# A change to a kernel

A Trainium2 kernel in raw Bass. Each change is traced through the code before it is run; then its result is given, and at the end why.

## The inputs

From the reference program:

~~~python
kernel_name = 'mk_adaln_ffn_d1_seqx_r8_26a2a9'
~~~

The reference program's inputs, by name, type and shape:

~~~text
x: float32 [32, 32, 256]
itok_B_0_7: int32 [32]
L0_cond_Wg: float32 [256, 1024]
L0_cond_Wu: float32 [256, 1024]
L0_cond_Wd: float32 [1024, 256]
L0_cond_Ag: float32 [8, 256, 16]
L0_cond_Bg: float32 [8, 16, 1024]
L0_cond_Au: float32 [8, 256, 16]
L0_cond_Bu: float32 [8, 16, 1024]
L0_cond_Ad: float32 [8, 1024, 16]
L0_cond_Bd: float32 [8, 16, 256]
L0_ffn_ln_w: float32 [256]
L0_ffn_ff_ln_w: float32 [256]
L0_ffn_wq: float32 [256, 2048]
L0_ffn_wk: float32 [256, 512]
L0_ffn_wv: float32 [256, 512]
L0_ffn_wo: float32 [2048, 256]
L0_ffn_wg: float32 [256, 16]
L0_ffn_w1: float32 [16, 256, 256]
L0_ffn_w3: float32 [16, 256, 256]
L0_ffn_w2: float32 [16, 256, 256]
~~~

## The kernel

This version passes the check below. Parts that the changes do not touch are left out, as marked.

~~~python
from contextlib import ExitStack
import numpy as np
import concourse.bass as bass
from concourse import mybir
ALU = mybir.AluOpType
ACT = mybir.ActivationFunctionType
F32 = mybir.dt.float32
F32R = mybir.dt.float32r
I32 = mybir.dt.int32
U32 = mybir.dt.uint32
AX = mybir.AxisListType
P = 128
SEQ = 32
D = 256
KD = D // P
T = 1024
NT = T // P
SPT = P // SEQ
GROUP = 512
# ... lines 20 to 25 stand in the diff
RANK = 16
HEADS, KVH, HD = 32, 8, 64
QPK = HEADS // KVH
KVP = KVH // 2
QKC = (HEADS + KVH) * HD // GROUP
NE, TOPK = 16, 4
EPS = 1e-5
SCALE = 1.0 / 8.0
WG, WU, BG, BU, WD, AD, MCOLS = 0, 256, 512, 640, 768, 1024, 1152
AG, AU, BD, HCOLS = 0, 256, 512, 768
QCHUNKS = (HEADS + 2 * KVH) * HD // GROUP
OCHUNKS = 4
ECOLS = 3 * KD * D
C_COS, C_SIN, C_MASK, C_LN, C_FF, C_EXP, C_EPS, CCOLS = 0, 64, 128, 384, 386, 388, 389, 390
def build(nc, x, seq_adapter, cond_head, cond_w, qkv_w, wo_w, gate_w, expert_w, norms, consts, out):
    with ExitStack() as ctx:
        cursor = [nc.sbuf_base + 31 & ~31]
        def sb(name, shape, dt=F32):
            size = 4 * int(np.prod(shape[1:]))
            t = nc.alloc_sbuf_tensor_at(name, shape, dt, offset=cursor[0])
            cursor[0] += size + 31 & ~31
            assert cursor[0] <= nc.sbuf_usable_end, (name, cursor[0], nc.sbuf_usable_end)
            return t
        def pair(name, shape):
            return sb(name + "_hi", shape, F32R), sb(name + "_lo", shape, F32R)
        def sem(name):
            return ctx.enter_context(nc.semaphore(name))
# ... lines 53 to 58 left out
        seq_ids = sb("seq_ids", [P, NT * SPT], I32)
        part_id = sb("part_id", [P, 1], I32)
        part_f = sb("part_f", [P, 1])
        row_off = sb("row_off", [P, NT * SPT])
        below = sb("below", [P, NT * SPT])
        amask = sb("amask", [P, NT * SPT])
        meansq1 = sb("meansq1", [P, NT])
        shifted1 = sb("shifted1", [P, NT])
        rstd1 = sb("rstd1", [P, NT])
# ... lines 68 to 73 stand in the diff
        overlay = cursor[0]
        x_rows = sb("x_rows", [P, TPG, D])
        head_hi, head_lo = pair("head", [P, HCOLS])
        cw_hi, cw_lo = pair("cw", [P, MH, MCOLS])
# ... lines 78 to 89 left out
        wo_hi, wo_lo = pair("wo", [P, KVP * QPK, D])
        h2T_hi, h2T_lo = pair("h2T", [P, KD, T])
        kT_blk = sb("kT_blk", [P, KVP, SPT, 2, 2, SEQ], F32R)
        v_blk_hi, v_blk_lo = pair("v_blk", [P, KVH, SPT, HD])
# ... lines 94 to 104 left out
        after = cursor[0]
# ... lines 106 to 108 left out
        zmax = sb("zmax", [P, KVH * SPT])
        zsum = sb("zsum", [P, KVH * SPT])
        zinv = sb("zinv", [P, KVP, 2, SPT])
        oT_hi, oT_lo = pair("oT", [P, KVP * QPK, P])
# ... lines 113 to 119 left out
        wtok = sb("wtok", [P, NT, NE])
        wT = sb("wT", [P, P])
        logit = sb("logit", [P, NT, NE])
        top8 = sb("top8", [P, NT, 8])
        topi = sb("topi", [P, NT, 8], U32)
        topi_f = sb("topi_f", [P, NT, TOPK])
        tope = sb("tope", [P, NT, TOPK])
# ... lines 127 to 134 stand in the diff
        mgated = sb("mgated", [P, 2, GROUP])
        mact = sb("mact", [P, 2, GROUP])
        mact_hi, mact_lo = pair("mactp", [P, 2, GROUP])
        assert cursor[0] <= end_of_attention
        w_dram = nc.dram_tensor("moe_weights", (NE, NT, P), F32, kind="Internal").ap()
        ringA = ps("ringA", [P, 2, GROUP])
        ringT = ps("ringT", [P, 2, GROUP])
        wide = ps("wide", [P, 4, GROUP])
        gu = [(ringA[:, 0, :], ringA[:, 1, :]), (ringT[:, 0, :], ringT[:, 1, :])]
# ... lines 144 to 150 left out
        NCH = 1 + MH + QCHUNKS + OCHUNKS + 1
        hi_in = [sem(f"hi_in{i}") for i in range(NCH)]
        lo_done = sem("lo_done")
# ... lines 154 to 163 left out
        c_full = sem("c_full")
# ... lines 165 to 170 left out
        h2T_hi_done, h2T_lo_done = sem("h2T_hi_done"), sem("h2T_lo_done")
        qk_full, qk_read, qk_roped = sem("qk_full"), sem("qk_read"), sem("qk_roped")
        kT_zero, blocks_zero, v_spread = sem("kT_zero"), sem("blocks_zero"), sem("v_spread")
        v_full, v_hi_done, v_lo_done = sem("v_full"), sem("v_hi_done"), sem("v_lo_done")
# ... lines 175 to 178 left out
        o_full, o_normed = sem("o_full"), sem("o_normed")
        oT_full, oT_hi_done, oT_lo_done = sem("oT_full"), sem("oT_hi_done"), sem("oT_lo_done")
        y_full, x1_done = sem("y_full"), sem("x1_done")
# ... lines 182 to 188 stand in the diff
        ew_lo_done = sem("ew_lo_done")
        ew_hi_in = [sem(f"ew_hi_in{i}") for i in range(2)]
        wbc_in = [sem(f"wbc_in{i}") for i in range(2)]
# ... lines 192 to 203 left out
        FIRST_WO = len(chunks)
        per = KVP * QPK // OCHUNKS
        chunks += [(wo_w[:, c * per:(c + 1) * per, :].rearrange("p k n -> p (k n)"),
                    wo_hi[:, c * per:(c + 1) * per, :].rearrange("p k n -> p (k n)"),
                    wo_lo[:, c * per:(c + 1) * per, :].rearrange("p k n -> p (k n)"))
                   for c in range(OCHUNKS)]
        chunks += [(gate_w, wg_hi[:, :, :].rearrange("p k n -> p (k n)"),
                    wg_lo[:, :, :].rearrange("p k n -> p (k n)"))]
        assert len(chunks) == NCH
        def wait(eng, semaphore, value):
            if isinstance(value, int) and value <= 0:
                return
            eng.wait_ge(semaphore, value)
        def xT_bank(g, k):
            return gu[0][k] if g == 0 else wide[:, 3, :]
        def xa_bank(g, i):
            return gu[1][i] if g == 0 else wide[:, 3, :]
# ... lines 221 to 227 stand in the diff
                         ringT[:, c % 2, :].rearrange("p (g s q) -> p g s q", g=QPK, s=SPT))]
            bank = ringT[:, 0, :].rearrange("p (a s k) -> p a s k", a=KVP, s=SPT)
            rows = [slice(j * HD, (j + 1) * HD) for j in range(2)]
            return [(kT_blk[row, :, :, part, j, :], bank[row, :, :, :]) for j, row in enumerate(rows)]
        def o_turned(a, oT):
            return (oT[:, a * QPK:(a + 1) * QPK, :].rearrange("p g (s q) -> p g s q", s=SPT),
                    ringT[:, a % 2, :].rearrange("p (s g q) -> p g s q", s=SPT, g=QPK))
        def lo_part(lo, full, hi):
            return dict(out=lo, in0=full, in1=hi.bitcast(F32), op=ALU.subtract)
        block = ctx.enter_context(nc.Block())
        @block.sync
        def _(sp):
            def raw(n, src, cols):
                wait(sp, lo_done, n - 1)
# ... lines 242 to 253 left out
            def spread_v(t):
                sp.wait_ge(v_lo_done, t + 1)
# ... lines 256 to 260 left out
            sp.wait_ge(blocks_zero, 2)
# ... lines 262 to 276 left out
            with sp.Fori(1, NE // 2) as i:
# ... lines 278 to 290 left out
        def _(pool):
            def load_hi(n):
                pool.dma_start(chunks[n][1], chunks[n][0]).then_inc(hi_in[n], 16)
            for n in range(FIRST_QKV):
# ... lines 295 to 300 stand in the diff
                    pool.wait_ge(ident_zero, 1)
                    pool.affine_select(out=ident[:, :], in_=ident[:, :], compare_op=ALU.not_equal, fill=1.0,
                                       base=0, pattern=[[-1, P]], channel_multiplier=1).then_inc(ident_done, 1)
            def split(n):
# ... lines 305 to 307 left out
                pool.wait_ge(lo_done, n)
                pool.tensor_tensor(**lo_part(lo, staging[:, n % 2, 0:hi.shape[-1]], hi)).then_inc(lo_done, 1)
            for n in range(2, FIRST_WO):
                split(n)
                if n - 2 + FIRST_QKV < FIRST_WO:
                    load_hi(n - 2 + FIRST_QKV)
            load_hi(NCH - 1)
            def row_scales(g):
                cols = slice(g * TPG, (g + 1) * TPG)
                pool.wait_ge(meansq1_done, TPG * (g + 1))
                pool.tensor_scalar(shifted1[:, cols], meansq1[:, cols], EPS, None, ALU.add).then_inc(shifted1_done, 1)
                pool.wait_ge(shifted1_done, g + 1)
                pool.tensor_tensor(rstd1[:, cols], shifted1[:, cols],
                                   cst[:, C_EXP:C_EXP + 1].broadcast_to([P, TPG]), ALU.pow).then_inc(rstd1_done, 1)
# ... lines 322 to 324 left out
            def attention_rows(t):
                wait(pool, kl_full, t)
                pool.tensor_tensor(hrow[:, 1, :], resid[:, t, :], rstd1[:, bass.ds(t, 1)].broadcast_to([P, D]),
                                   ALU.mult).then_inc(h_ready, 1)
            def rope_add(t, c):
# ... lines 330 to 334 left out
                for f in range(2):
                    last = pool.tensor_tensor(rot[:, :, f, :], cos[:, :, f, :], sin[:, :, 1 - f, :], ALU.add)
                last.then_inc(qk_roped, 1)
            def shift(t):
                pool.wait_ge(zmax_done, t + 1)
                zv = z[:, :, :, :].rearrange("p a n k -> p (a n) k")
                pool.tensor_tensor(zv, zv, zmax[:, :].unsqueeze(2).broadcast_to([P, KVH * SPT, SEQ]),
                                   ALU.subtract).then_inc(z_shifted, 1)
            def moe_rows(t):
                pool.wait_ge(meansq2_done, t + 1)
                pool.tensor_tensor(shifted2[:, :], meansq2[:, :], cst[:, C_EPS:C_EPS + 1], ALU.add).then_inc(shifted2_done, 1)
                pool.wait_ge(shifted2_done, t + 1)
                pool.tensor_tensor(rstd2[:, :], shifted2[:, :], cst[:, C_EXP:C_EXP + 1], ALU.pow).then_inc(rstd2_done, 1)
                pool.wait_ge(rstd2_done, t + 1)
                if not (isinstance(t, int) and t == 0):
                    pool.wait_ge(kl_full, t + 4)
                pool.tensor_tensor(hrow[:, 0, :], resid[:, t, :], rstd2[:, 0:1].broadcast_to([P, D]),
                                   ALU.mult).then_inc(h2_ready, 1)
            attention_rows(0)
            attention_rows(1)
            rope_add(0, 0)
# ... lines 356 to 368 stand in the diff
                    attention_rows(t + 2)
                if moe:
                    moe_rows(t - 2)
# ... lines 372 to 375 left out
            attend(0, moe=False)
            for n in range(FIRST_WO, NCH):
                split(n)
            attend(1, moe=False)
            attend(2)
            with pool.Fori(3, NT - 2) as t:
# ... lines 382 to 390 stand in the diff
                               ).then_inc(ew_hi_in[b], 16)
            def expert_lo(e, b, i):
                pool.wait_ge(ew_hi_in[b], 16 * (i + 1))
                pool.wait_ge(ew_raw_in[b], 16 * (i + 1))
                pool.tensor_tensor(**lo_part(ew_lo[:, b, :], ew_raw[:, b, :], ew_hi[:, b, :])).then_inc(ew_lo_done, 1)
# ... lines 396 to 408 stand in the diff
            experts(NE // 2 - 1, last=True)
        @block.scalar
        def _(act_e):
# ... lines 412 to 431 left out
            def rows_out(g):
                act_e.wait_ge(c_full, g + 1)
# ... lines 434 to 439 left out
            def kl_hi(moe, attn):
                if moe is not None:
                    for k in range(KD):
                        last = copy(h2T_hi[:, k, bass.ds(moe * P, P)], kl_bank(moe)[:, k * P:(k + 1) * P],
                                    cst[:, C_FF + k:C_FF + k + 1])
                    last.then_inc(h2T_hi_done, 1)
                if attn is not None:
                    for k in range(KD):
                        last = copy(hT_hi[:, k, :], attn_bank(attn)[:, k * P:(k + 1) * P],
                                    cst[:, C_LN + k:C_LN + k + 1])
                    last.then_inc(hT_hi_done, 1)
            def v_part(t):
                act_e.wait_ge(v_full, t + 1)
                wait(act_e, zsum_done, t)
                wait(act_e, v_spread, 16 * 2 * SPT * t)
                copy(v_hi[:, :], ringA[:, 1, :]).then_inc(v_hi_done, 1)
            def residual_square(t):
                act_e.wait_ge(x1_done, t + 1)
                wait(act_e, shifted2_done, t)
                act_e.wait_ge(meansq1_done, NT) if isinstance(t, int) and t == 0 else wait(act_e, meansq2_done, t)
                act_e.activation(hrow[:, 0, :], resid[:, t, :], ACT.Square, scale=D ** -0.5,
                                 accum_out=meansq2[:, :]).then_inc(meansq2_done, 1)
            def turned_hi(t):
                for c in range(QKC):
                    act_e.wait_ge(qkT_full, QKC * t + c + 1)
                    for dst, src in turned(c, 0, qT_hi):
                        last = copy(dst, src)
                    last.then_inc(qkT_hi_done, 1)
            def outputs_hi(t, a):
                act_e.wait_ge(oT_full, KVP * t + a + 1)
                copy(*o_turned(a, oT_hi)).then_inc(oT_hi_done, 1)
            def attend(t, before=True, attn=True, moe=True, rows=True):
# ... lines 472 to 478 left out
                act_e.activation(zv, zv, ACT.Exp).then_inc(prob_done, 1)
# ... lines 480 to 482 left out
                for j in range(2):
                    act_e.wait_ge(pT_full, 2 * t + j + 1)
                    copy(pT_hi[:, j * 4:(j + 1) * 4, :].rearrange("p a n -> p (a n)"), ringT[:, j, :]).then_inc(pT_hi_done, 1)
# ... lines 486 to 517 left out
            attend(0, before=False, moe=False)
            attend(1, moe=False)
# ... lines 520 to 522 left out
            attend(NT - 2, rows=False)
            attend(NT - 1, attn=False, rows=False)
            residual_square(NT - 2)
            for a in range(KVP):
# ... lines 527 to 538 stand in the diff
                for b in range(2):
                    for s in range(4):
                        step = i * 8 + (4 * b + s)
                        act_e.wait_ge(m_full, step + 1)
                        wait(act_e, m_gated, step - 1)
                        act_e.activation(msilu[:, s % 2, :], gu[1 - s % 2][0], ACT.Silu).then_inc(m_silu, 1)
                        act_e.wait_ge(m_act, step + 1)
                        wait(act_e, m_used, step - 1)
                        copy(mact_hi[:, s % 2, :], mact[:, s % 2, :]).then_inc(m_hi, 1)
            experts(0)
            with act_e.Fori(1, NE // 2) as i:
                experts(i)
        @block.vector
        def _(dve):
            def first_split(n):
# ... lines 554 to 556 left out
                dve.tensor_tensor(**lo_part(lo, staging[:, n, 0:hi.shape[-1]], hi)).then_inc(lo_done, 1)
# ... lines 558 to 567 left out
            dve.tensor_scalar(row_off[:, :], seq_ids[:, :], -float(RANK), part_f[:, 0:1], ALU.mult, ALU.add).then_inc(mask_done, 1)
            dve.wait_ge(mask_done, 2)
            dve.tensor_scalar(below[:, :], row_off[:, :], RANK - 0.5, None, ALU.is_le).then_inc(mask_done, 1)
            dve.wait_ge(mask_done, 3)
# ... lines 572 to 577 stand in the diff
                return dve.tensor_tensor(dst.rearrange("p (s n) -> p s n", n=SEQ), src.rearrange("p (s n) -> p s n", n=SEQ),
                                         picked, ALU.mult)
            def xa_mask(g, i):
                dve.wait_ge(xa_full, 2 * g + i + 1)
# ... lines 582 to 585 left out
            def down_a(g):
                dve.wait_ge(act_used, MH * (g + 1))
                wait(dve, meansq1_done, TPG * g)
                masked(xa[:, 1, :], g, wide[:, 2, :]).then_inc(da_masked, 1)
                dve.wait_ge(da_hi_done, g + 1)
                dve.tensor_tensor(**lo_part(da_lo[:, :], xa[:, 1, :], da_hi[:, :])).then_inc(da_lo_done, 1)
            def hidden(s):
                dve.wait_ge(silu_done, s + 1)
                dve.tensor_tensor(act[:, s % 2, :], silu_g[:, s % 2, :], gu[s % 2][1], ALU.mult).then_inc(act_done, 1)
                dve.wait_ge(act_hi_done, s + 1)
                dve.tensor_tensor(**lo_part(act_lo[:, s % 2, :], act[:, s % 2, :], act_hi[:, s % 2, :])).then_inc(act_lo_done, 1)
            def kl_lo(moe, attn):
                if moe is not None:
                    for k in range(KD):
                        last = dve.scalar_tensor_tensor(
                            out=h2T_lo[:, k, bass.ds(moe * P, P)], in0=kl_bank(moe)[:, k * P:(k + 1) * P],
                            scalar=cst[:, C_FF + k:C_FF + k + 1], in1=h2T_hi[:, k, bass.ds(moe * P, P)].bitcast(F32),
                            op0=ALU.mult, op1=ALU.subtract)
                    last.then_inc(h2T_lo_done, 1)
                if attn is not None:
                    for k in range(KD):
                        last = dve.scalar_tensor_tensor(
                            out=hT_lo[:, k, :], in0=attn_bank(attn)[:, k * P:(k + 1) * P],
                            scalar=cst[:, C_LN + k:C_LN + k + 1], in1=hT_hi[:, k, :].bitcast(F32),
                            op0=ALU.mult, op1=ALU.subtract)
                    last.then_inc(hT_lo_done, 1)
            def rope_products(t, c):
                dve.wait_ge(qk_full, QKC * t + c + 1)
                wait(dve, qk_roped, QKC * t + c - 1)
                heads = GROUP // HD
                src = ringA[:, c % 2, :].rearrange("p (h d) -> p h d", d=HD)
                for dst, col in ((qc, C_COS), (qs, C_SIN)):
# ... lines 618 to 625 stand in the diff
            def residual(t):
                dve.wait_ge(y_full, t + 1)
                dve.tensor_tensor(resid[:, t, :], ringA[:, 0, 0:D], resid[:, t, :], ALU.add).then_inc(x1_done, 1)
            for i in range(2):
# ... lines 630 to 632 left out
            for s in range(MH * NG):
# ... lines 634 to 643 left out
                    dve.wait_ge(hT_hi_done, 1)
                    kl_lo(None, 0)
            rope_products(0, 0)
# ... lines 647 to 653 stand in the diff
                    dve.wait_ge(qkT_hi_done, QKC * t + c + 1)
                    for (hi, src), (lo, _src) in zip(turned(c, 0, qT_hi), turned(c, 1, qT_lo)):
                        last = dve.tensor_tensor(**lo_part(lo, src, hi))
                    last.then_inc(qkT_lo_done, 1)
            def rows_low(moe, attn):
                if moe is not None:
                    dve.wait_ge(h2T_hi_done, moe + 1)
                if attn is not None:
                    dve.wait_ge(hT_hi_done, attn + 1)
                kl_lo(moe, attn)
            def outputs_low(t, a):
                dve.wait_ge(oT_hi_done, KVP * t + a + 1)
                dve.tensor_tensor(**lo_part(o_turned(a, oT_lo)[0], o_turned(a, oT_hi)[1], o_turned(a, oT_hi)[0])
                                  ).then_inc(oT_lo_done, 1)
            def probs_low(t, j):
                dve.wait_ge(pT_hi_done, 2 * t + j + 1)
                half = slice(j * 4, (j + 1) * 4)
                dve.tensor_tensor(**lo_part(pT_lo[:, half, :].rearrange("p a n -> p (a n)"), ringT[:, j, :],
                                            pT_hi[:, half, :].rearrange("p a n -> p (a n)"))).then_inc(pT_lo_done, 1)
            def mask_scores(t):
                dve.wait_ge(s_full, t + 1)
                dve.wait_ge(v_spread, 16 * 2 * SPT * (t + 1))
                mask = cst[:, C_MASK:C_MASK + 2 * P].unsqueeze(1).broadcast_to([P, KVP, 2 * P])
                zv = z[:, :, :, :].rearrange("p a n k -> p a (n k)")
                for part, more in ((0, mask), (1, zv)):
# ... lines 679 to 681 left out
                    dve.scalar_tensor_tensor(out=zv, in0=src, scalar=SCALE, in1=more,
                                             op0=ALU.mult, op1=ALU.add).then_inc(z_masked, 1)
                dve.wait_ge(z_masked, 2 * t + 2)
                dve.tensor_reduce(zmax[:, :], z[:, :, :, :].rearrange("p a n k -> p (a n) k"), AX.X, ALU.max).then_inc(zmax_done, 1)
            def sums(t):
                dve.wait_ge(prob_done, t + 1)
                dve.tensor_reduce(zsum[:, :], z[:, :, :, :].rearrange("p a n k -> p (a n) k"), AX.X, ALU.add).then_inc(zsum_done, 1)
                dve.wait_ge(zsum_done, t + 1)
                dve.reciprocal(zinv[:, :, :, :].rearrange("p a j s -> p (a j s)"), zsum[:, :]).then_inc(zinv_done, 1)
            def norm(t):
                dve.wait_ge(o_full, t + 1)
                dve.wait_ge(zinv_done, t + 1)
                for a in range(KVP):
                    inv = zinv[:, a, :, :].unsqueeze(3).broadcast_to([P, 2, SPT, HD])
                    dve.tensor_tensor(o_rows[:, :, a, :].rearrange("p s (j d) -> p j s d", j=2),
                                      wide[:, a, :].rearrange("p (j s d) -> p j s d", j=2, s=SPT), inv, ALU.mult).then_inc(o_normed, 1)
            def attend(t, before=True, attn=True, moe=True, rows=True):
# ... lines 699 to 722 left out
                if rows or moe:
                    rows_low(t - 2 if moe else None, t + 2 if rows else None)
                if before:
                    residual(t - 1)
# ... lines 727 to 733 stand in the diff
            with dve.Fori(3, NT - 2) as t:
                attend(t)
            attend(NT - 2, rows=False)
# ... lines 737 to 778 stand in the diff
                        step = i * 8 + (4 * b + s)
                        dve.wait_ge(m_silu, step + 1)
                        if s == 0:
                            dve.wait_ge(wbc_in[b], (i + 1) * 16)
                        n = s // 2
                        dve.tensor_tensor(mgated[:, s % 2, :], msilu[:, s % 2, :], wbc[:, b, n * GROUP:(n + 1) * GROUP],
                                          ALU.mult).then_inc(m_gated, 1)
                        dve.wait_ge(m_gated, step + 1)
                        dve.tensor_tensor(mact[:, s % 2, :], mgated[:, s % 2, :], gu[1 - s % 2][1], ALU.mult).then_inc(m_act, 1)
                        dve.wait_ge(m_hi, step + 1)
                        dve.tensor_tensor(**lo_part(mact_lo[:, s % 2, :], mact[:, s % 2, :], mact_hi[:, s % 2, :])).then_inc(m_lo, 1)
            experts(0)
            with dve.Fori(1, NE // 2) as i:
# ... lines 792 to 794 left out
            for h in range(4):
                dve.tensor_tensor(resid[:, 2 * h:2 * h + 2, :].rearrange("p t d -> p (t d)"), wide[:, h, :],
                                  x_fin[:, 2 * h:2 * h + 2, :].rearrange("p t d -> p (t d)"), ALU.add).then_inc(out_rows, 1)
        @block.tensor
        def _(pe):
            def product(out, st, mv, first, last):
                terms = ((st[0], mv[0]), (st[0], mv[1]), (st[1], mv[0]))
                for i, (a, b) in enumerate(terms):
                    mm = pe.matmul(out, a, b, start=first and i == 0, stop=last and i == 2, skip_group_check=True)
                return mm
            def turn_x(g, k):
# ... lines 806 to 808 left out
                for i in range(TPG):
                    mm = pe.transpose(xT_bank(g, k)[:, i * P:(i + 1) * P], x_rows[:, i, k * P:(k + 1) * P], ident[:, :])
                mm.then_inc(xT_full, 1)
            def x_adapters(g, i):
                pe.wait_ge(xT_lo_done, KD * (g + 1))
                pe.wait_ge(lo_done, 1)
                if g > 0 and i > 0:
                    pe.wait_ge(xa_masked, 2 * g + i)
                for k in range(KD):
                    c = (AG, AU)[i] + k * P
                    mm = product(xa_bank(g, i), (head_hi[:, c:c + P], head_lo[:, c:c + P]),
                                 (xT[g][0][:, k, :], xT[g][1][:, k, :]), k == 0, k == KD - 1)
                mm.then_inc(xa_full, 1)
            def gate_up(s):
                g, m = s // MH, s % MH
                pe.wait_ge(lo_done, 2 + m)
# ... lines 825 to 833 left out
                for i, c in enumerate((BG, BU)):
                    pe.wait_ge(xa_lo_done, 2 * g + i + 1)
                    mm = product(gu[m % 2][i], (cw_hi[:, m, c:c + P], cw_lo[:, m, c:c + P]),
                                 (xa_parts[g][0][:, i, :], xa_parts[g][1][:, i, :]), False, True)
                mm.then_inc(pair_full, 1)
            def down(s):
# ... lines 840 to 843 left out
                for i in range(TPG):
                    tok = slice(i * P, (i + 1) * P)
                    product(wide[:, i // 2, (i % 2) * D:(i % 2 + 1) * D], (act_hi[:, h, tok], act_lo[:, h, tok]),
                            (cw_hi[:, m, WD:WD + D], cw_lo[:, m, WD:WD + D]), m == 0 and i % 2 == 0, False)
                mm = product(wide[:, 2, :], (cw_hi[:, m, AD:AD + P], cw_lo[:, m, AD:AD + P]),
                             (act_hi[:, h, :], act_lo[:, h, :]), m == 0, m == MH - 1)
                mm.then_inc(act_used, 1)
            def down_b(g):
                pe.wait_ge(da_lo_done, g + 1)
                for i in range(TPG):
                    tok = slice(i * P, (i + 1) * P)
                    mm = product(wide[:, i // 2, (i % 2) * D:(i % 2 + 1) * D], (da_hi[:, tok], da_lo[:, tok]),
                                 (head_hi[:, BD:BD + D], head_lo[:, BD:BD + D]), False, i % 2 == 1)
                mm.then_inc(c_full, 1)
            def rows_turned(moe, attn):
                if moe is not None:
                    pe.wait_ge(h2_ready, moe + 1)
                    for k in range(KD):
                        mm = pe.transpose(kl_bank(moe)[:, k * P:(k + 1) * P], hrow[:, 0, k * P:(k + 1) * P], ident[:, :])
                if attn is not None:
                    pe.wait_ge(h_ready, attn + 1)
                    for k in range(KD):
                        mm = pe.transpose(attn_bank(attn)[:, k * P:(k + 1) * P], hrow[:, 1, k * P:(k + 1) * P], ident[:, :])
                mm.then_inc(kl_full, 1)
            def project(t, c):
                if isinstance(t, int) and t == 0:
                    pe.wait_ge(lo_done, FIRST_QKV + c + 1)
                if c == 0:
                    pe.wait_ge(hT_lo_done, t + 1)
                    wait(pe, x1_done, t - 2)
                    if isinstance(t, int) and t == 0:
                        pe.wait_ge(act_done, MH * NG - 1)
                elif c == 1:
                    wait(pe, v_lo_done, t)
                else:
                    pe.wait_ge(qk_read, QKC * t + c - 1)
                for k in range(KD):
                    mm = product(ringA[:, c % 2, :], (hT_hi[:, k, :], hT_lo[:, k, :]),
                                 (qkvw_hi[:, c, k, :], qkvw_lo[:, c, k, :]), k == 0, k == KD - 1)
                mm.then_inc(qk_full if c < QKC else v_full, 1)
            def turn_qk(t, c):
                pe.wait_ge(qk_roped, QKC * t + c + 1)
                if isinstance(t, int) and t == 0 and c == 0:
                    pe.wait_ge(act_done, MH * NG)
# ... lines 888 to 891 left out
                for n in range(GROUP // P):
                    mm = pe.transpose(ringT[:, c % 2, n * P:(n + 1) * P], qr[:, c, n * P:(n + 1) * P], ident[:, :])
                mm.then_inc(qkT_full, 1)
            def scores(t):
                if isinstance(t, int) and t == 0:
                    pe.wait_ge(meansq1_done, NT)
                wait(pe, o_normed, KVP * t)
                for a in range(KVP):
                    pe.wait_ge(qkT_lo_done, QKC * t + a + 2)
                    bank = wide[:, a, :].rearrange("p (x s k) -> p x s k", x=4, s=SPT)
                    for s in range(SPT):
                        k_ = kT_blk[:, a, s, :, :, :].rearrange("p x j k -> p (x j k)")
                        for i, qT in enumerate((qT_hi, qT_lo)):
                            mm = pe.matmul(bank[:, :, s, :], qT[:, a, s, :], k_, start=i == 0, stop=i == 1, skip_group_check=True)
                mm.then_inc(s_full, 1)
            def turn_p(t, j, before):
                if j == 0:
                    pe.wait_ge(prob_done, t + 1)
                if before:
                    pe.wait_ge(oT_lo_done, KVP * (t - 1) + 3 + j)
# ... lines 912 to 915 left out
                for a in range(KVP):
                    n = j * 4 + a
                    rows = z[:, n // 2, (n % 2) * SPT:(n % 2 + 1) * SPT, :].rearrange("p s k -> p (s k)")
                    mm = pe.transpose(ringT[:, j, a * P:(a + 1) * P], rows, ident[:, :])
                mm.then_inc(pT_full, 1)
            def heads_out(t):
                pe.wait_ge(v_lo_done, t + 1)
                pe.wait_ge(v_spread, 16 * 2 * SPT * (t + 1))
                for h in range(KVH):
# ... lines 925 to 927 left out
                    mm = product(wide[:, h // 2, (h % 2) * D:(h % 2 + 1) * D], (pT_hi[:, h, :], pT_lo[:, h, :]), v_, True, True)
                mm.then_inc(o_full, 1)
            def turn_o(t, a):
                pe.wait_ge(o_normed, KVP * t + a + 1)
                if a < 2 and isinstance(t, int) and t == NT - 1:
                    pe.wait_ge(*((pT_lo_done, 2 * NT) if a == 0 else (h2T_lo_done, NT - 2)))
                elif a == 0:
                    pe.wait_ge(qkT_lo_done, QKC * (t + 2))
                elif a == 1:
                    if not isinstance(t, int) or t + 2 < NT:
                        pe.wait_ge(hT_lo_done, t + 3)
                    if isinstance(t, int):
                        wait(pe, h2T_lo_done, t - 1)
                else:
                    pe.wait_ge(oT_lo_done, KVP * t + a - 1)
                for s in range(SPT):
                    mm = pe.transpose(ringT[:, a % 2, s * P:(s + 1) * P], o_rows[:, s, a, :], ident[:, :])
                mm.then_inc(oT_full, 1)
            def attention_out(t, part, attn=True):
                if part == 0:
                    pe.wait_ge(oT_lo_done, KVP * (t + 1))
                    if isinstance(t, int) and t == 0:
                        pe.wait_ge(lo_done, FIRST_WO + OCHUNKS)
                    if attn:
                        pe.wait_ge(qk_read, QKC * (t + 3))
                    else:
                        pe.wait_ge(x1_done, t)
                for n in range(part * QPK, (part + 1) * QPK):
                    mm = product(ringA[:, 0, 0:D], (oT_hi[:, n, :], oT_lo[:, n, :]), (wo_hi[:, n, :], wo_lo[:, n, :]),
                                 n == 0, n == KVP * QPK - 1)
                if part == KVP - 1:
                    mm.then_inc(y_full, 1)
# ... lines 960 to 964 left out
            for s in range(MH * NG):
# ... lines 966 to 977 left out
                elif s == ROWS_STEP:
                    rows_turned(None, 0)
            project(0, 0)
            down(MH * NG - 1)
            project(0, 1)
            down_b(1)
            for c in range(2, QCHUNKS):
                project(0, c)
            for c in range(QKC):
# ... lines 987 to 992 stand in the diff
                    project(t + 1, 0)
                if before:
                    turn_o(t - 1, 0)
                    turn_o(t - 1, 1)
                if attn:
                    project(t + 1, 1)
                if before:
                    turn_o(t - 1, 2)
                if attn:
                    project(t + 1, 2)
                if before:
# ... lines 1004 to 1009 stand in the diff
                    project(t + 1, 4)
                heads_out(t)
                if attn:
                    project(t + 1, QKC)
                for c in range(QKC):
                    if before and c < KVP - 1:
                        attention_out(t - 1, c, attn)
# ... lines 1017 to 1020 left out
                elif moe:
                    pe.wait_ge(pT_lo_done, 2 * (t + 1))
                if rows or moe:
                    rows_turned(t - 2 if moe else None, t + 2 if rows else None)
                if before:
                    attention_out(t - 1, KVP - 1, attn)
            attend(0, before=False, moe=False)
            attend(1, moe=False)
            attend(2)
            with pe.Fori(3, NT - 2) as t:
# ... lines 1031 to 1056 stand in the diff
                        tok = slice(n * GROUP, (n + 1) * GROUP)
                        mm = product(gu[1 - j][i], (ew_hi[:, b, c:c + P], ew_lo[:, b, c:c + P]),
                                     (h2T_hi[:, k, tok], h2T_lo[:, k, tok]), k == 0, k == KD - 1)
                mm.then_inc(m_full, 1)
            def down_e(e, b, n, j, last=False):
                pe.wait_ge(m_lo, e * 4 + (2 * n + j + 1))
                c = (2 * KD + j) * D
                for i in range(TPG):
                    tile = n * TPG + i
                    tok = slice(i * P, (i + 1) * P)
                    mm = product(wide[:, tile // 2, (tile % 2) * D:(tile % 2 + 1) * D], (mact_hi[:, j, tok], mact_lo[:, j, tok]),
                                 (ew_hi[:, b, c:c + D], ew_lo[:, b, c:c + D]), False, last)
                mm.then_inc(m_used, 1)
            def seed(tiles):
# ... lines 1071 to 1086 stand in the diff
                        b2, n2, j2 = STEPS[s + 2]
                        gate_up_e(i * 2 + b2, b2, n2, j2)
# ... lines 1089 to 1095 stand in the diff
            experts(NE // 2 - 1, last=True)
            pe.wait_ge(m_used, 4 * NE)
            pe.nop().then_inc(acc_full, 1)
_INPUTS = ["x", "seq_adapter", "cond_head", "cond_w", "qkv_w", "wo_w", "gate_w", "expert_w", "norms", "consts"]
def lay_out(inputs):
# ... lines 1101 to 1116 left out
    gate = ktiles(i["L0_ffn_wg"]).reshape(P, KD * NE)
# ... lines 1118 to 1141 left out
~~~

## The check

Each version is built for the chip and then run in the instruction-level simulator with its race detector on. The run must end, and the outputs must be finite and agree with the reference within bounds. A version can fail by a data race, a semaphore race, a deadlock, NaN or inf, wrong values, a read of memory that it has not written, or a refusal by the build. The simulator fills memory that was never written with NaN and refuses most reads of bytes that still belong to an earlier tile.

## Change 1, to the kernel above

~~~diff
--- before.py
+++ after.py
@@ -20,6 +20,8 @@
 NG = T // GROUP
 TPG = GROUP // P
 X_STEP, XA_STEP, ROWS_STEP = 2, 4, 12
+ROUTE = (0, NT - 2, NT)
+ROUTE_STEPS = 10
 HID = 1024
 MH = HID // P
 NAD = 8
@@ -68,6 +70,8 @@
         meansq2 = sb("meansq2", [P, 1])
         shifted2 = sb("shifted2", [P, 1])
         rstd2 = sb("rstd2", [P, 1])
+        eidx = sb("eidx", [P, NE], I32)
+        eidx_f = sb("eidx_f", [P, NE])
         wg_hi, wg_lo = pair("wgate", [P, KD, NE])
         qkv_at = cursor[0]
         qkvw_hi, qkvw_lo = pair("qkvw", [P, QCHUNKS, KD, GROUP])
@@ -127,8 +131,6 @@
         gsum = sb("gsum", [P, NT])
         ginv = sb("ginv", [P, NT])
         gate = sb("gate", [P, NT, TOPK])
-        eidx = sb("eidx", [P, NE], I32)
-        eidx_f = sb("eidx_f", [P, NE])
         hit = sb("hit", [P, NT, TOPK, NE])
         x_fin = sb("x_fin", [P, NT, D])
         msilu = sb("msilu", [P, 2, GROUP])
@@ -182,7 +184,7 @@
         meansq2_done, shifted2_done, rstd2_done = sem("meansq2_done"), sem("shifted2_done"), sem("rstd2_done")
         logit_full, logit_done = sem("logit_full"), sem("logit_done")
         route_step, top_exp = sem("route_step"), sem("top_exp")
-        eidx_done = sem("eidx_done")
+        eidx_done, eidx_f_done = sem("eidx_done"), sem("eidx_f_done")
         wT_full, wT_done, w_out = sem("wT_full"), sem("wT_done"), sem("w_out")
         seed_done = sem("seed_done")
         ew_raw_in = [sem(f"ew_raw_in{i}") for i in range(2)]
@@ -221,7 +223,7 @@
         def attn_bank(t):
             return wide[:, 3, D:2 * D] if isinstance(t, int) and t == 0 else ringT[:, 1, D:2 * D]
         def kl_bank(moe):
-            return ringT[:, 0, :] if isinstance(moe, int) and moe == NT - 1 else ringT[:, 1, :]
+            return wide[:, 3 - (moe - (NT - 2)), :] if isinstance(moe, int) and moe >= NT - 2 else ringT[:, 1, :]
         def turned(c, part, qT):
             if c > 0:
                 return [(qT[:, c - 1, :, :].rearrange("p s (g q) -> p g s q", g=QPK),
@@ -295,6 +297,7 @@
                 load_hi(n)
                 if n == 0:
                     pool.memset(ident[:, :], 0.0).then_inc(ident_zero, 1)
+                    pool.iota(eidx[:, :], pattern=[[1, NE]], base=0, channel_multiplier=0).then_inc(eidx_done, 1)
                     pool.iota(part_id[:, :], pattern=[[0, 1]], base=0, channel_multiplier=1).then_inc(mask_step, 1)
                     pool.memset(cst[:, C_EXP:C_EXP + 1], -0.5).then_inc(powers_set, 1)
                     pool.memset(cst[:, C_EPS:C_EPS + 1], EPS).then_inc(powers_set, 1)
@@ -356,13 +359,13 @@
             pool.wait_ge(act_used, MH * NG)
             pool.memset(kT_blk[:, :, :, :, :, :].rearrange("p a s x j k -> p (a s x j k)").bitcast(F32), 0.0).then_inc(kT_zero, 1)
             rope_add(0, 1)
-            pool.wait_ge(c_full, NG)
-            for n in range(FIRST_WO, FIRST_WO + OCHUNKS):
-                load_hi(n)
             rope_add(0, 2)
             row_scales(1)
             rope_add(0, 3)
+            pool.memset(v_blk_lo[:, :, :, :].rearrange("p h s d -> p (h s d)").bitcast(F32), 0.0).then_inc(blocks_zero, 1)
             rope_add(0, 4)
+            for n in range(FIRST_WO, FIRST_WO + OCHUNKS):
+                load_hi(n)
             pool.wait_ge(rstd1_done, NG)
             def attend(t, moe=True, rows=True, attn=True):
                 if rows:
@@ -382,9 +385,7 @@
                 attend(t)
             attend(NT - 2, rows=False)
             attend(NT - 1, rows=False, attn=False)
-            moe_rows(NT - 2)
-            moe_rows(NT - 1)
-            def expert_split(e, b, first=False):
+            def expert_load(e, b, first=False):
                 if not first:
                     pool.wait_ge(m_used, 4 * (e - 1))
                 pool.dma_start(ew_hi[:, b, :], expert_w[bass.ds(e, 1), :, :].rearrange("o p n -> (o p) n")
@@ -396,13 +397,16 @@
             def experts(i, first=False, last=False):
                 for b in range(2):
                     e = i * 2 + b
-                    if not (last and b == 1):
-                        expert_split(e + 1, 1 - b, first and b == 0)
+                    if not (last and b == 1) and not (first and b == 0):
+                        expert_load(e + 1, 1 - b)
                         expert_lo(e + 1, 1 - b, i + b)
             pool.wait_ge(v_full, NT)
-            pool.iota(eidx[:, :], pattern=[[1, NE]], base=0, channel_multiplier=0).then_inc(eidx_done, 1)
-            expert_split(0, 0, True)
+            expert_load(0, 0, True)
             expert_lo(0, 0, 0)
+            moe_rows(NT - 2)
+            expert_load(1, 1, True)
+            expert_lo(1, 1, 0)
+            moe_rows(NT - 1)
             experts(0, first=True)
             with pool.Fori(1, NE // 2 - 1) as i:
                 experts(i)
@@ -527,12 +531,16 @@
                 outputs_hi(NT - 1, a)
             act_e.wait_ge(kl_full, NT + 3)
             kl_hi(NT - 2, None)
+            def route_exp(g):
+                ts = slice(ROUTE[g], ROUTE[g + 1])
+                act_e.wait_ge(route_step, ROUTE_STEPS * g + 2)
+                act_e.activation(tope[:, ts, :].rearrange("p t k -> p (t k)"), gate[:, ts, :].rearrange("p t k -> p (t k)"),
+                                 ACT.Exp).then_inc(top_exp, 1)
+            route_exp(0)
             residual_square(NT - 1)
             act_e.wait_ge(kl_full, NT + 4)
             kl_hi(NT - 1, None)
-            act_e.wait_ge(route_step, 3)
-            act_e.activation(tope[:, :, :].rearrange("p t k -> p (t k)"), gate[:, :, :].rearrange("p t k -> p (t k)"),
-                             ACT.Exp).then_inc(top_exp, 1)
+            route_exp(1)
             act_e.wait_ge(wT_full, 1)
             copy(wT[:, :], wide[:, 3, 0:P]).then_inc(wT_done, 1)
             def experts(i):
@@ -572,6 +580,8 @@
             dve.scalar_tensor_tensor(out=amask[:, :], in0=row_off[:, :], scalar=0.0, in1=below[:, :],
                                      op0=ALU.is_ge, op1=ALU.mult).then_inc(mask_done, 1)
             dve.wait_ge(mask_done, 4)
+            dve.wait_ge(eidx_done, 1)
+            dve.tensor_copy(eidx_f[:, :], eidx[:, :]).then_inc(eidx_f_done, 1)
             first_split(1)
             def masked(dst, g, src):
                 picked = amask[:, g * TPG * SPT:(g + 1) * TPG * SPT].unsqueeze(2).broadcast_to([P, TPG * SPT, SEQ])
@@ -618,8 +628,6 @@
                     table = cst[:, col:col + HD].unsqueeze(1).broadcast_to([P, heads, HD])
                     last = dve.tensor_tensor(dst[:, c % 2, :].rearrange("p (h d) -> p h d", d=HD), src, table, ALU.mult)
                 last.then_inc(qk_read, 1)
-            def zero_blocks(blk):
-                dve.memset(blk[:, :, :, :].rearrange("p h s d -> p (h s d)").bitcast(F32), 0.0).then_inc(blocks_zero, 1)
             def v_low(t):
                 dve.wait_ge(v_hi_done, t + 1)
                 dve.tensor_tensor(**lo_part(v_lo[:, :], ringA[:, 1, :], v_hi[:, :])).then_inc(v_lo_done, 1)
@@ -647,7 +655,7 @@
             down_a(1)
             for c in range(1, QKC - 1):
                 rope_products(0, c)
-            zero_blocks(v_blk_hi)
+            dve.memset(v_blk_hi[:, :, :, :].rearrange("p h s d -> p (h s d)").bitcast(F32), 0.0).then_inc(blocks_zero, 1)
             rope_products(0, QKC - 1)
             def turned_low(t):
                 for c in range(QKC):
@@ -727,7 +735,6 @@
             v_low(0)
             turned_low(0)
             rows_low(None, 1)
-            zero_blocks(v_blk_lo)
             attend(0, before=False, moe=False)
             attend(1, moe=False)
             attend(2)
@@ -737,42 +744,46 @@
             attend(NT - 1, attn=False, rows=False)
             for a in range(KVP):
                 outputs_low(NT - 1, a)
+            def route(g):
+                ts, n = slice(ROUTE[g], ROUTE[g + 1]), ROUTE[g + 1] - ROUTE[g]
+                done = ROUTE_STEPS * g
+                dve.wait_ge(logit_full, g + 1)
+                dve.tensor_copy(logit[:, ts, :].rearrange("p t e -> p (t e)"), ringA[:, 1, ROUTE[g] * NE:ROUTE[g + 1] * NE]
+                                ).then_inc(logit_done, 1)
+                dve.wait_ge(logit_done, g + 1)
+                for t in range(ROUTE[g], ROUTE[g + 1]):
+                    last = dve.max(top8[:, t, :], logit[:, t, :])
+                last.then_inc(route_step, 1)
+                dve.wait_ge(route_step, done + 1)
+                dve.tensor_tensor(gate[:, ts, :], top8[:, ts, 0:TOPK], top8[:, ts, 0:1].broadcast_to([P, n, TOPK]),
+                                  ALU.subtract).then_inc(route_step, 1)
+                for t in range(ROUTE[g], ROUTE[g + 1]):
+                    last = dve.max_index(topi[:, t, :], top8[:, t, :], logit[:, t, :])
+                last.then_inc(route_step, 1)
+                dve.wait_ge(route_step, done + 3)
+                dve.tensor_copy(topi_f[:, ts, :], topi[:, ts, 0:TOPK]).then_inc(route_step, 1)
+                dve.wait_ge(route_step, done + 4)
+                hits = hit[:, ts, :, :].rearrange("p t k e -> p (t k) e")
+                dve.tensor_tensor(hits, topi_f[:, ts, :].rearrange("p t k -> p (t k)").unsqueeze(2).broadcast_to([P, n * TOPK, NE]),
+                                  eidx_f[:, :].unsqueeze(1).broadcast_to([P, n * TOPK, NE]), ALU.is_equal).then_inc(route_step, 1)
+                dve.wait_ge(top_exp, g + 1)
+                dve.tensor_reduce(gsum[:, ts], tope[:, ts, :], AX.X, ALU.add).then_inc(route_step, 1)
+                dve.wait_ge(route_step, done + 6)
+                dve.reciprocal(ginv[:, ts], gsum[:, ts]).then_inc(route_step, 1)
+                dve.wait_ge(route_step, done + 7)
+                dve.tensor_tensor(gate[:, ts, :], tope[:, ts, :], ginv[:, ts].unsqueeze(2).broadcast_to([P, n, TOPK]),
+                                  ALU.mult).then_inc(route_step, 1)
+                dve.wait_ge(route_step, done + 8)
+                dve.tensor_tensor(hits, hits, gate[:, ts, :].rearrange("p t k -> p (t k)").unsqueeze(2).broadcast_to(
+                    [P, n * TOPK, NE]), ALU.mult).then_inc(route_step, 1)
+                dve.wait_ge(route_step, done + 9)
+                dve.tensor_reduce(wtok[:, ts, :], hit[:, ts, :, :].rearrange("p t k e -> p t e k"), AX.X, ALU.add).then_inc(route_step, 1)
+            dve.wait_ge(eidx_f_done, 1)
             rows_low(NT - 2, None)
+            route(0)
             residual(NT - 1)
             rows_low(NT - 1, None)
-            dve.wait_ge(logit_full, 1)
-            dve.tensor_copy(logit[:, :, :].rearrange("p t e -> p (t e)"), ringA[:, 1, 0:NT * NE]).then_inc(logit_done, 1)
-            dve.wait_ge(logit_done, 1)
-            for t in range(NT):
-                last = dve.max(top8[:, t, :], logit[:, t, :])
-            last.then_inc(route_step, 1)
-            dve.wait_ge(route_step, 1)
-            for t in range(NT):
-                last = dve.max_index(topi[:, t, :], top8[:, t, :], logit[:, t, :])
-            last.then_inc(route_step, 1)
-            dve.tensor_tensor(gate[:, :, :], top8[:, :, 0:TOPK], top8[:, :, 0:1].broadcast_to([P, NT, TOPK]),
-                              ALU.subtract).then_inc(route_step, 1)
-            dve.wait_ge(route_step, 3)
-            dve.tensor_copy(topi_f[:, :, :], topi[:, :, 0:TOPK]).then_inc(route_step, 1)
-            dve.wait_ge(eidx_done, 1)
-            dve.tensor_copy(eidx_f[:, :], eidx[:, :]).then_inc(route_step, 1)
-            dve.wait_ge(route_step, 5)
-            dve.tensor_tensor(hit[:, :, :, :].rearrange("p t k e -> p (t k) e"),
-                              topi_f[:, :, :].rearrange("p t k -> p (t k)").unsqueeze(2).broadcast_to([P, NT * TOPK, NE]),
-                              eidx_f[:, :].unsqueeze(1).broadcast_to([P, NT * TOPK, NE]), ALU.is_equal).then_inc(route_step, 1)
-            dve.wait_ge(top_exp, 1)
-            dve.tensor_reduce(gsum[:, :], tope[:, :, :], AX.X, ALU.add).then_inc(route_step, 1)
-            dve.wait_ge(route_step, 7)
-            dve.reciprocal(ginv[:, :], gsum[:, :]).then_inc(route_step, 1)
-            dve.wait_ge(route_step, 8)
-            dve.tensor_tensor(gate[:, :, :], tope[:, :, :], ginv[:, :].unsqueeze(2).broadcast_to([P, NT, TOPK]),
-                              ALU.mult).then_inc(route_step, 1)
-            dve.wait_ge(route_step, 9)
-            hits = hit[:, :, :, :].rearrange("p t k e -> p (t k) e")
-            dve.tensor_tensor(hits, hits, gate[:, :, :].rearrange("p t k -> p (t k)").unsqueeze(2).broadcast_to(
-                [P, NT * TOPK, NE]), ALU.mult).then_inc(route_step, 1)
-            dve.wait_ge(route_step, 10)
-            dve.tensor_reduce(wtok[:, :, :], hit[:, :, :, :].rearrange("p t k e -> p t e k"), AX.X, ALU.add).then_inc(route_step, 1)
+            route(1)
             def experts(i):
                 for b in range(2):
                     for s in range(4):
@@ -987,6 +998,15 @@
                 turn_qk(0, c)
             pe.wait_ge(qkT_lo_done, 4)
             rows_turned(None, 1)
+            def logits(tiles, last=False):
+                for t in tiles:
+                    pe.wait_ge(h2T_lo_done, t + 1)
+                    for k in range(KD):
+                        tok = slice(t * P, (t + 1) * P)
+                        mm = product(ringA[:, 1, t * NE:(t + 1) * NE], (h2T_hi[:, k, tok], h2T_lo[:, k, tok]),
+                                     (wg_hi[:, k, :], wg_lo[:, k, :]), k == 0, k == KD - 1)
+                if last:
+                    mm.then_inc(logit_full, 1)
             def attend(t, before=True, attn=True, moe=True, rows=True):
                 scores(t)
                 if attn:
@@ -1004,6 +1024,10 @@
                     turn_o(t - 1, 3)
                 if attn:
                     project(t + 1, 3)
+                else:
+                    pe.wait_ge(lo_done, NCH)
+                    pe.wait_ge(v_lo_done, NT)
+                    logits(range(NT - 3))
                 turn_p(t, 0, before)
                 turn_p(t, 1, before)
                 if attn:
@@ -1031,26 +1055,13 @@
                 attend(t)
             attend(NT - 2, rows=False)
             attend(NT - 1, attn=False, rows=False)
-            for a in range(KVP):
-                turn_o(NT - 1, a)
-            pe.wait_ge(oT_lo_done, KVP * NT)
-            rows_turned(NT - 2, None)
-            for a in range(KVP):
-                attention_out(NT - 1, a, False)
-            rows_turned(NT - 1, None)
-            pe.wait_ge(h2T_lo_done, NT)
-            pe.wait_ge(lo_done, NCH)
-            for t in range(NT):
-                for k in range(KD):
-                    tok = slice(t * P, (t + 1) * P)
-                    mm = product(ringA[:, 1, t * NE:(t + 1) * NE], (h2T_hi[:, k, tok], h2T_lo[:, k, tok]),
-                                 (wg_hi[:, k, :], wg_lo[:, k, :]), k == 0, k == KD - 1)
-            mm.then_inc(logit_full, 1)
             def gate_up_e(e, b, n, j):
                 step = e * 4 + (2 * n + j)
                 if n == 0 and j == 0:
                     pe.wait_ge(ew_lo_done, e + 1)
                 wait(pe, m_act, step - 1)
+                if isinstance(e, int) and step == 1:
+                    pe.wait_ge(logit_done, 2)
                 for i in range(2):
                     for k in range(KD):
                         c = (i * KD + k) * D + j * P
@@ -1071,16 +1082,29 @@
                 for tile in tiles:
                     pe.matmul(wide[:, tile // 2, (tile % 2) * D:(tile % 2 + 1) * D], ident[:, :], resid[:, tile, :],
                               start=tile % 2 == 0, stop=False, skip_group_check=True)
+            STEPS = [(b, n, j) for b in range(2) for n in range(2) for j in range(2)]
+            turn_o(NT - 1, 0)
+            turn_o(NT - 1, 1)
+            logits([NT - 3], True)
+            turn_o(NT - 1, 2)
+            turn_o(NT - 1, 3)
+            pe.wait_ge(x1_done, 4)
+            seed(range(4))
+            rows_turned(NT - 2, None)
+            for a in range(KVP):
+                attention_out(NT - 1, a, False)
+            pe.wait_ge(logit_done, 1)
+            logits([NT - 2])
             gate_up_e(0, 0, 0, 0)
-            pe.wait_ge(logit_done, 1)
-            pe.wait_ge(o_normed, SPT * NT)
+            rows_turned(NT - 1, None)
+            logits([NT - 1], True)
             pe.wait_ge(x1_done, NT)
-            seed(range(NT - 2))
-            pe.wait_ge(route_step, 11)
+            seed(range(4, NT - 2))
+            gate_up_e(0, *STEPS[1])
+            pe.wait_ge(route_step, ROUTE_STEPS * 2)
             pe.transpose(wide[:, 3, 0:P], wtok[:, :, :].rearrange("p t e -> p (t e)"), ident[:, :]).then_inc(wT_full, 1)
             pe.wait_ge(wT_done, 1)
             seed(range(NT - 2, NT))
-            STEPS = [(b, n, j) for b in range(2) for n in range(2) for j in range(2)]
             def experts(i, last=False):
                 for s, (b, n, j) in enumerate(STEPS):
                     if s + 2 < len(STEPS):
@@ -1089,7 +1113,6 @@
                     elif not last:
                         gate_up_e(i * 2 + 2, *STEPS[s + 2 - len(STEPS)])
                     down_e(i * 2 + b, b, n, j, last and b == 1)
-            gate_up_e(0, *STEPS[1])
             experts(0)
             with pe.Fori(1, NE // 2 - 1) as i:
                 experts(i)
~~~

### Trace

1. Hunks in order.
- Constants `ROUTE = (0, 6, 8)`, `ROUTE_STEPS = 10`.
- `eidx`, `eidx_f` move ahead of `overlay`; new semaphore `eidx_f_done`.
- `kl_bank(6)` becomes `wide[:, 3, :]`, `kl_bank(7)` becomes `wide[:, 2, :]`.
- Pool: the `eidx` iota moves to the start.
- Pool: the `c_full >= NG` wait is removed, the `wo_hi` loads move behind `rope_add(0, 4)`, and the `v_blk_lo` memset is added after `rope_add(0, 3)`.
- Pool: loads and splits of experts 0 and 1 interleave with `moe_rows(6)`, `moe_rows(7)`.
- Scalar: `route_exp(g)` in two groups.
- Vector: early `eidx_f` copy; its `v_blk_lo` memset goes; `route(0)`, `route(1)`.
- Tensor: `logits` is split over `ringA[:, 1]`; the tail is reordered (`seed`, `rows_turned`, `gate_up_e`); the `oT_lo_done >= KVP * NT` and `o_normed >= SPT * NT` waits are removed.

2. `eidx`. Pool's iota increments `eidx_done`; Vector waits for 1 and copies; `dve.wait_ge(eidx_f_done, 1)` precedes both `route` calls. Both buffers lie before `overlay`. The layout grows by 128 bytes; the total cannot be formed from the printed lines.

3. Can the `wo_hi` loads and the `v_blk_lo` memset overwrite live conditioning buffers? `wo_hi` and `v_blk_lo` are declared after `x_rows`, `head`, `cw`; the lines that reset the cursor are left out. The last reader of `head_hi/lo`, `da_hi/lo` is `down_b(1)`. Tensor order: `project(0, 0)`, `down(15)`, `project(0, 1)`, `down_b(1)`, `project(0, 2..)`. The body of `rope_add` with its waits is left out, but it reads `qc`/`qs`, which `rope_products(t, c)` writes after `qk_full >= QKC*t + c + 1`. So `rope_add(0, 3)` follows `project(0, 3)`, which is issued after `down_b(1)`. The Trainium skill, page "TensorE: Matmul & The Clock Gate", states that matmuls start and end in program order. The memset after `rope_add(0, 3)` and the loads after `rope_add(0, 4)` therefore follow `down_b(1)`. Vector's `down_a(1)` precedes `rope_products(0, 1..)` and is consumed by `down_b(1)` through `da_lo_done`. Whether Scalar's `rows_out(1)` touches those SBUF bytes is in omitted lines; the removed wait covered only Tensor's `c_full`, not Scalar.

4. `blocks_zero`. One increment from Vector, one from Pool; `sp.wait_ge(blocks_zero, 2)` needs both. No wait for 1 is printed.

5. `route_step` counts per group: max (1), subtract (2), max_index (3), `topi_f` (4), hits (5), `gsum` (6), reciprocal (7), gate (8), hits product (9), `wtok` (10). Ten, equal to `ROUTE_STEPS`. Scalar waits for 2 and 12, the subtract. Vector's second write of `gate[:, ts]` follows `top_exp >= g + 1`. Reads of `hits` in step 9 follow wait `done + 8`, which includes increment 5. Group slices 0:6 and 6:8 are disjoint. Tensor waits for 20 before transposing `wtok`.

6. `logits(range(5))` in `attend(7)`. It waits `lo_done >= NCH` (gate weights split), `v_lo_done >= 8` (last reads of `ringA[:, 1]`; Vector's read followed `v_hi_done`), and `h2T_lo_done >= t + 1`, at most 5. `h2T_lo_done` reaches 5 from `rows_low(4, ..)` in `attend(6)`, which depends on Tensor's `rows_turned(4)` in `attend(6)`: already issued. Pool's `split` of chunk `NCH - 1` runs after its `attend(0)`. `v_low(7)` depends on `project(7, QKC)` in `attend(6)`; its place in Vector's order is left out. Each tile's `start` clears the bank's written bits only; earlier tiles are finished and keep their data, and columns `t*16` are disjoint.

7. Bank `ringA[:, 1]` in the tail. `logits([5], True)` gives `logit_full = 1`; Vector reads columns 0:96 and gives `logit_done = 1`. Tensor waits `logit_done >= 1` before `logits([6])`. `logits([7], True)` gives 2; Vector reads 96:128. `gate_up_e(0,0,0,0)` has `j = 0` and writes `gu[1]`, the `ringT` banks. `gate_up_e(0,0,0,1)` writes `gu[0]` after `logit_done >= 2`; `x1_done >= NT` covers `ringA[:, 0]`. Inside `experts(0)` the steps begin at 2, so that wait occurs once.

8. `seed(range(4))` writes `wide` banks 0 and 1, read by `norm(7)` for `a = 0, 1`. `turn_o(7, 3)` waits `o_normed >= 32`, which covers all four banks and replaces the removed wait. `x1_done >= 4` covers `resid[:, 0:4]`. `rows_turned(6)` writes bank 3 under the same `o_normed` wait; it no longer touches `ringT`, so the `oT_lo_done` wait is not needed there.

9. Bank 2: `rows_turned(7)` writes it; Scalar reads after `kl_full >= 12`, Vector after `h2T_hi_done >= 8`. `seed(range(4, 6))` overwrites bank 2 after `logits([7])` waited `h2T_lo_done >= 8`. Bank 3: the `wtok` transpose follows `h2T_lo_done >= 7` from `logits([6])`. `seed(6, 7)` follows `wT_done`. Even tiles start each bank; odd tiles meet cleared bits and overwrite.

10. `ringT` reuse by `gate_up_e(0,0,0,0)`. Last readers are `outputs_hi/low(7, a)`; `attention_out(7, 0)` waited `oT_lo_done >= 32`. It reads `h2T` tokens 0:512, tiles 0 to 3, complete. Steps with `n = 1` follow `h2T_lo_done >= 8`.

11. Do MoE buffers overlap live attention buffers now that `route(0)` runs earlier? The routing buffers are declared after a cursor reset in omitted lines. Originally they were first written after all of `attention_out(7)`; now `route(0)` can overlap it, while `oT`, `wo`, `h2T` are live. Adding up the printed MoE buffers after `wtok`: about 4 KiB of routing, `x_fin` 8 KiB, 20 KiB of `msilu` to `mact_lo`. Expert buffers were loaded after only `v_full >= NT`, and `qkv_at` marks the 48 KiB `qkvw` pair, dead from that point. Where the routing buffers start is not printed, so no conflict can be shown. Expert 1's load has the same `v_full >= NT` guard.

12. Deadlock in the tail? Pool: `expert_lo(0)`, `moe_rows(6)`, `expert_lo(1)`, `moe_rows(7)`. `ew_raw_in` comes from Sync lines left out; originally expert 1's split also preceded any `m_used` wait. `moe_rows(7)` needs `kl_full >= 11` (`rows_turned(6)`) and `meansq2_done >= 8`. Scalar: `kl_hi(6)`, `route_exp(0)`, `residual_square(7)`. Vector: `rows_low(6)`, `route(0)`, `residual(7)`. Tensor gives `logit_full = 1` before `rows_turned(6)`; `route(0)` then completes with `route_exp(0)`; `y_full = 8` follows; `logit_done >= 1` holds. `ew_lo_done >= 1` precedes `gate_up_e(0)`. `rows_turned(7)` gets `h2_ready = 8`. `logits([5])` needs `h2T_lo_done >= 6` from Vector's `attend(7)`; `turn_o(7, 1)` already waited for `NT - 2 = 6`. No cycle.

13. Expert counts. `experts(0, first=True)` skips `b = 0`; `b = 1` loads expert 2 after `m_used >= 4` and splits with `i + b = 1`, waiting 32 on slot 0. `ew_lo_done` still rises in expert order 0, 1, 2.

14. `hrow[:, 0]`: `residual_square(7)` writes it while `rows_turned(6)` read it; `x1_done >= 8` follows `y_full = 8`, issued after `rows_turned(6)`.

15. Weighing. No printed line yields a fault. The riskiest new access is Pool's `v_blk_lo` memset and the `wo_hi` loads without `c_full`; the chain `qk_full` after `down_b(1)` into `rope_add(0, 3)` closes it. The placement of routing buffers during `route(0)` rests on unprinted lines. The forecast is a pass, with a data race as the main alternative.

Verdict before the run: it passes the check (chance of passing: 66 in 100).

### Result

The version passed the check.

## Why change 1 passed

A near version failed with a data race:

~~~text
PsumBankConflict: PSUM bank conflict (core 0): PE WRITE(ringA) and the earlier DVE READ(ringA) both use PSUM bank 1, partitions 0-31, and nothing orders them: the earlier instruction is DVE instruction #350 and engine PE is only synchronized with DVE instructions through #349.
Prior Instruction I-1840 : DVE TensorCopy wait:S[logit_full]>=1 out=[dt.float32@logit_123_set:[[128, 128], [1, 96]]] in=[dt.float32@ringA_set+512:[[1024, 128], [1, 96]]]  update:S[logit_done]++1
[cut]
~~~

From that version to this one:

~~~diff
--- before.py
+++ after.py
@@ -1094,4 +1094,5 @@
             for a in range(KVP):
                 attention_out(NT - 1, a, False)
+            pe.wait_ge(logit_done, 1)
             logits([NT - 2])
             gate_up_e(0, 0, 0, 0)
~~~

The change splits the logits over `ringA[:, 1]`, PSUM bank 1, so Tensor writes that bank again after Vector has begun reading it. `logits([NT - 3], True)` raises `logit_full` to 1, and `route(0)` copies columns 0:96. `logits([NT - 2])` then writes columns 96:112 of the same bank. The columns are disjoint, but the Trainium skill, page "PSUM — Partial Sum Buffer", states that two engines on one bank and quadrant collide whatever the address, with status 1004 and wrong reads. `pe.wait_ge(logit_done, 1)` before `logits([NT - 2])` orders the write after the copy.

The near version lacks that line. Its message names I-1840, the 96-column copy, as DVE instruction #350, with PE synchronized only through #349. The PE write is cut from the message, but the code fixes it as `logits([NT - 2])`: it is the first write to `ringA[:, 1]` after `logit_full` reaches 1, and the next one, `logits([NT - 1], True)`, waits for `h2T_lo_done >= 8`, which Vector gives after `route(0)`. The waits left before it, among them `oT_lo_done` and `h2T_lo_done >= 7` inside `logits`, reach only `rows_low(NT - 2, None)`, which Vector issues just ahead of `route(0)`. The same rule makes `logit_done >= 2` necessary before `gate_up_e(0, *STEPS[1])` writes `gu[0]` (removal not run). Earlier, one copy followed all logits, and `pe.wait_ge(logit_done, 1)` preceded the bank's reuse.

On a chip. No chip run of this version is shown, and a pass in the simulator leaves that open.

The trace in hindsight. Step 7 decided it: "Tensor waits `logit_done >= 1` before `logits([6])`", the line whose absence the near version's message exposes. Step 15 ranked the Pool memset and `wo_hi` loads as riskiest instead. Step 11's sizes of `qkvw` and of `msilu` to `mact_lo` hold (each half of `qkvw` is 6 × 2 × 512 × 4 bytes = 24 KiB, and the five buffers from `msilu` to `mact_lo` are 4 KiB each), but they carried no argument. Step 11 is false in "Expert buffers were loaded after only `v_full >= NT`": before the change, Pool's loads of `ew_hi` also came after `moe_rows(NT - 1)`, which waits for `meansq2_done >= 8` and so follows all of attention; the change moves the loads of experts 0 and 1 ahead of that point. Steps 3, 4, 6, 11 and 12 rested partly on left-out lines (`rope_add` waits, cursor resets, Sync loads). The simulator pass settles those doubts about overlap and deadlock for the simulator only.

To carry over. When a matmul result is split into groups that share one PSUM bank and another engine reads each group early, check that every later matmul into that bank is ordered after that read, for example by a wait on the reader's completion semaphore, even when the columns are disjoint.
